# A change to a kernel

A Trainium2 kernel in Tile for eight cores. Each change is traced through the code before it is run; then its result is given, and at the end why.

## The inputs

From the reference program:

~~~python
kernel_name = 'mk_xattn_ffn_d1_seqx_r2_f5041a'
~~~

The reference program's inputs, by name, type and shape, before any split over the cores:

~~~text
x: bfloat16 [64, 512, 512]
ctx_1024: bfloat16 [64, 77, 512]
L0_xattn_Wq: bfloat16 [512, 16, 32]
L0_xattn_Wk: bfloat16 [512, 4, 32]
L0_xattn_Wv: bfloat16 [512, 4, 32]
L0_xattn_Wo: bfloat16 [32, 512]
L0_ffn_weight: bfloat16 [512, 512]
L0_ffn_bias: bfloat16 [512]
~~~

## The kernel

This version passes the check below.

~~~python
import numpy as np
import ml_dtypes
from contextlib import ExitStack
from concourse import mybir, bass
from concourse.libnrt import get_dma_mask_from_physical, PhysicalAddress, logical_to_physical_core_id
F = mybir.ActivationFunctionType
A = mybir.AluOpType
AX = mybir.AxisListType
E = mybir.EngineType
bf = mybir.dt.bfloat16
f16 = mybir.dt.float16
f32 = mybir.dt.float32
NB = 8
NSLOT = 5
NTOK = 77
OFF = 1536.0
CRED = 2
NPIECE = [4, 4, 4, 2, 1]
RD_LO, RD_HI = 1e-18, 1e18
LN127 = float(np.log(127.0))
def input_shard_spec():
    return {
        "x": (("core_a", "core_b", "hbm"), None, None),
        "ctx_1024": (("core_a", "core_b", "hbm"), None, None),
    }
def _tables():
    d = 32
    inv = 1.0 / 10000.0 ** (np.arange(0, d, 2, dtype=np.float32) / d)
    def tab(pos):
        ang = pos[None, :].astype(np.float32) * inv[:, None].astype(np.float32)
        ang = np.repeat(ang, 2, axis=0)
        ang = np.tile(ang, (4, 1))
        return np.cos(ang).astype(np.float32), np.sin(ang).astype(np.float32)
    pos = np.array([4 * p + j for j in range(4) for p in range(128)])
    cq, sq = tab(pos)
    ck, sk = tab(np.arange(NTOK))
    return np.concatenate([cq, sq], 1), np.concatenate([ck, sk], 1)
def kernel(tc, ins, outs):
    nc = tc.nc
    out = outs[0]
    x, ctx = ins["x"], ins["ctx_1024"]
    Wq, Wk, Wv, Wo = (ins["L0_xattn_" + n] for n in ("Wq", "Wk", "Wv", "Wo"))
    Wf, bias_in = ins["L0_ffn_weight"], ins["L0_ffn_bias"]
    V, S_, T, G, SY = nc.vector, nc.scalar, nc.tensor, nc.gpsimd, nc.sync
    tq, tk = _tables()
    d_tq = nc.inline_tensor(tq.astype(ml_dtypes.bfloat16), name="d_tq")
    d_tk = nc.inline_tensor(tk, name="d_tk")
    d_idb = nc.inline_tensor(np.eye(128, dtype=ml_dtypes.bfloat16), name="d_idb")
    d_id = nc.inline_tensor(np.eye(128, dtype=np.float32), name="d_id")
    inv_sqrt = 1.0 / np.sqrt(32.0)
    nc.scalar.preload_act_table_set("natural_log_exp_and_others")
    with ExitStack() as es:
        cp = es.enter_context(tc.sbuf_pool(name="c", bufs=1))
        pp = es.enter_context(tc.psum_pool(name="ps", bufs=1))
        p1s = es.enter_context(ExitStack())
        p1 = p1s.enter_context(tc.sbuf_pool(name="p1", bufs=1))
        wp = p1s.enter_context(tc.sbuf_pool(name="w", bufs=2))
        def aux(shape, dt=f32):
            return pp.tile(shape, dt, tag="fill", name="aux", bufs=1)
        def ps(shape, dt=f32, tag="ps"):
            return pp.tile(shape, dt, tag=tag, name="ps", bufs=2)
        xts = {}
        def load_x(b):
            t = wp.tile([128, 4, 512], bf, name="xin", bufs=9)
            SY.dma_start(out=t[:], in_=x[b].rearrange("(p j) e -> p j e", j=4))
            xts[b] = t
        idb = cp.tile([128, 128], bf, name="idb")
        SY.dma_start(out=idb[:], in_=d_idb[:, :])
        load_x(0)
        ctxs = p1.tile([128, 5, 512], bf, name="ctxs")
        cf = ctx.rearrange("b a e -> (b a) e")
        SY.dma_start(out=ctxs[:, 0:3, :], in_=cf[0:384].rearrange("(t p) e -> p t e", p=128))
        wk = p1.tile([128, 4, 4, 32], bf, name="wk")
        SY.dma_start(out=wk[:], in_=Wk.rearrange("(c p) h d -> p c h d", p=128))
        wq = p1.tile([128, 4, 4, 4, 32], bf, name="wq")
        SY.dma_start(out=wq[:].rearrange("p c k g d -> p c (k g d)"),
                     in_=Wq.rearrange("(c p) h d -> p c (h d)", p=128))
        tabk = p1.tile([128, 2, NTOK], f32, name="tabk")
        SY.dma_start(out=tabk[:].rearrange("p a n -> p (a n)"), in_=d_tk[:, :])
        tabb = p1.tile([128, 2, 512], bf, name="tabb")
        SY.dma_start(out=tabb[:].rearrange("p a n -> p (a n)"), in_=d_tq[:, :])
        load_x(1)
        wv = p1.tile([128, 4, 128], bf, name="wv")
        SY.dma_start(out=wv[:], in_=Wv.rearrange("(c p) h d -> p c (h d)", p=128))
        wo = p1.tile([128, 512], bf, name="wo")
        for h in range(4):
            SY.dma_start(out=wo[32 * h:32 * h + 32, :], in_=Wo[:, :])
        load_x(2)
        SY.dma_start(out=ctxs[:, 3, :], in_=cf[384:512])
        SY.dma_start(out=ctxs[0:104, 4, :], in_=cf[512:616])
        for b in range(3, NB):
            load_x(b)
        wfl = wp.tile([128, 4, 512], bf, tag="xin", name="wf", bufs=9)
        SY.dma_start(out=wfl[:], in_=Wf.rearrange("(c p) k -> p c k", p=128))
        idf = cp.tile([128, 128], f32, name="idf")
        SY.dma_start(out=idf[:], in_=d_id[:, :])
        lrow = cp.tile([97, 128], bf, name="lrow")
        rrow = cp.tile([97, 512], bf, name="rrow")
        G.memset(lrow[:], 0.0)
        G.memset(rrow[:], 0.0)
        G.memset(lrow[0:1, :], OFF)
        G.memset(lrow[32:33, :], OFF)
        SY.dma_start(out=rrow[64:65, :], in_=bias_in.rearrange("(o n) -> o n", o=1))
        eps = cp.tile([128, 1], f32, name="eps")
        offt = cp.tile([128, 1], f32, name="offt")
        zero = cp.tile([128, 1], f32, name="zero")
        V.memset(zero[:], 0.0)
        idh = cp.tile([128, 128], f16, name="idh")
        G.tensor_copy(idh[:], idf[:])
        ones = cp.tile([128, 128], f32, name="ones")
        G.memset(ones[:], 1.0)
        v1 = p1.tile([NTOK, NB, 4, 33], bf, name="v1")
        G.memset(v1[:, :, :, 32:33], 1.0)
        wkp = p1.tile([128, 4, 4, 16, 2], bf, name="wkp")
        wkv = wk[:].rearrange("p c h (i t) -> p (c h i) t", t=2)
        wkpv = wkp[:].rearrange("p c h i t -> p (c h i) t")
        wqa = p1.tile([128, 4, 4, 32], f32, name="wqa")
        wqb = p1.tile([128, 4, 4, 32], f32, name="wqb")
        wqs = p1.tile([128, 4, 128], bf, name="wqs")
        xhall = cp.tile([128, NB, 4, 512], bf, name="xh")
        xh = [xhall[:, b] for b in range(NB)]
        mv = cp.tile([128, NB, 4, 2], f32, name="mv")
        lnv = cp.tile([128, NB, 4], f32, name="lnv")
        rstd = cp.tile([128, NB, 4], f32, name="rstd")
        negm = p1.tile([128, NB, 4], f32, name="negm")
        def bn(b, j):
            st = wp.tile([128, 6], f32, name="st", bufs=8)
            V.bn_stats(st[:], xts[b][:, j, :])
            V.bn_aggr(mv[:, b, j, :], st[:])
        def rstd_(b, part=False):
            with tc.high_priority(offset=300):
                rstd__(b, part)
        def rstd__(b, part):
            S_.activation(lnv[:, b, :], mv[:, b, :, 1], F.Ln, bias=eps[:])
            S_.activation(rstd[:, b, :], lnv[:, b, :], F.Exp, scale=-0.5)
            n = 2 if part else 4
            V.tensor_scalar(negm[:, b, 0:n], mv[:, b, 0:n, 0], -1.0, None, A.mult)
        nmrs = cp.tile([128, NB, 4], f32, name="nmrs")
        def nmr_(b):
            V.tensor_tensor(nmrs[:, b, :], negm[:, b, :], rstd[:, b, :], A.mult)
        s12 = cp.tile([128, NB, 2, 4], f32, name="s12")
        def act_mean(b, js):
            for j in js:
                jk = wp.tile([128, 512], bf, name="jk", bufs=2)
                S_.activation(jk[:], xts[b][:, j, :], F.Identity, accum_out=s12[:, b, 0, j:j + 1])
            sl = slice(js[0], js[-1] + 1)
            V.tensor_scalar(mv[:, b, sl, 0], s12[:, b, 0, sl], 1.0 / 512, None, A.mult)
            V.tensor_scalar(negm[:, b, sl], s12[:, b, 0, sl], -1.0 / 512, None, A.mult)
        def act_var(b, js):
            for j in js:
                jk = wp.tile([128, 512], bf, name="jk", bufs=2)
                S_.activation(jk[:], xts[b][:, j, :], F.Square, bias=negm[:, b, j:j + 1], accum_out=s12[:, b, 1, j:j + 1])
            sl = slice(js[0], js[-1] + 1)
            V.tensor_scalar(mv[:, b, sl, 1], s12[:, b, 1, sl], 1.0 / 512, None, A.mult)
        def xhat(b, j, eng):
            if eng is S_:
                S_.activation(xh[b][:, j, :], xts[b][:, j, :], F.Identity, bias=nmrs[:, b, j:j + 1], scale=rstd[:, b, j:j + 1])
                return
            eng.tensor_scalar(xh[b][:, j, :], xts[b][:, j, :], negm[:, b, j:j + 1], rstd[:, b, j:j + 1], A.add, A.mult)
        ctxT = [p1.tile([128, 4, 384], bf, name="ctxT0"), p1.tile([128, 4, 308], bf, name="ctxT1")]
        kcall = p1.tile([128, 2, 308], bf, name="kc")
        kc = [kcall[:, hf, :] for hf in range(2)]
        ksall = p1.tile([128, 2, 308], bf, name="ks")
        ks = [ksall[:, hf, :] for hf in range(2)]
        ck = tabk[:, 0:1, :].broadcast_to([128, 4, NTOK])
        sk = tabk[:, 1:2, :].broadcast_to([128, 4, NTOK])
        wkpf = wkp[:].rearrange("p c h i t -> p c (h i t)")
        wkf = wk[:].rearrange("p c h d -> p c (h d)")
        def ctx_T(hf, cs_):
            for c in cs_:
                if hf == 0:
                    pt = ps([128, 384], bf)
                    for t in range(3):
                        T.transpose(pt[:, 128 * t:128 * t + 128], ctxs[:, t, 128 * c:128 * c + 128], idb[:])
                    S_.copy(ctxT[0][:, c, :], pt[:])
                else:
                    pt = aux([128, 2, 128], bf)
                    T.transpose(pt[:, 0, :], ctxs[:, 3, 128 * c:128 * c + 128], idb[:])
                    T.transpose(pt[:, 1, 0:104], ctxs[0:104, 4, 128 * c:128 * c + 128], idb[0:104, 0:104])
                    G.tensor_copy(ctxT[1][:, c, 0:76], ctxT[0][:, c, 308:384])
                    V.tensor_copy(ctxT[1][:, c, 76:308], pt[:].rearrange("p u t -> p (u t)")[:, 0:232])
        kts = {}
        def kproj_mm(hf, u):
            if u == 0:
                t1 = wp.tile([128, 4, 4, NTOK], bf, name="kt", bufs=1)
                kts[hf] = t1
            w_ = (wkf, wkpf)[u]
            kp = aux([128, 4, NTOK])
            for c in range(4):
                T.matmul(kp[:].rearrange("p b a -> p (b a)"), w_[:, c, :], ctxT[hf][:, c, 0:308], start=c == 0, stop=c == 3)
            kts[hf, u] = kp
        def kproj_rope(hf, u):
            kp, t1 = kts[hf, u], kts[hf]
            if hf == 1:
                kb = wp.tile([128, 4, NTOK], bf, name="kb", bufs=2)
                S_.copy(kb[:], kp[:])
                G.tensor_tensor(t1[:, 2 * u], kb[:], ck, A.mult)
                G.tensor_tensor(t1[:, 2 * u + 1], kb[:], sk, A.mult)
                if u == 1:
                    G.tensor_tensor(kc[hf].rearrange("p (b a) -> p b a", b=4), t1[:, 0], t1[:, 3], A.add)
                    G.tensor_tensor(ks[hf].rearrange("p (b a) -> p b a", b=4), t1[:, 1], t1[:, 2], A.subtract)
                return
            V.tensor_tensor(t1[:, 2 * u], kp[:], ck, A.mult)
            V.tensor_tensor(t1[:, 2 * u + 1], kp[:], sk, A.mult)
            if u == 1:
                V.tensor_tensor(kc[hf].rearrange("p (b a) -> p b a", b=4), t1[:, 0], t1[:, 3], A.add)
                V.tensor_tensor(ks[hf].rearrange("p (b a) -> p b a", b=4), t1[:, 1], t1[:, 2], A.subtract)
        def vproj(hf):
            vp = aux([NTOK, 4, 128])
            for bb in range(4):
                for c in range(4):
                    T.matmul(vp[:, bb, :], ctxT[hf][:, c, NTOK * bb:NTOK * bb + NTOK], wv[:, c, :], start=c == 0, stop=c == 3)
            S_.copy(v1[:, 4 * hf:4 * hf + 4, :, 0:32], vp[:].rearrange("p b (h d) -> p b h d", h=4))
        wbar4 = cp.tile([128, 1], bf, name="wbar4")
        woc = cp.tile([128, 512], bf, name="woc")
        def out_proj():
            wosum = p1.tile([128, 1], f32, name="wosum")
            wbar = p1.tile([128, 1], f32, name="wbar")
            S_.activation(woc[:], wo[:], F.Identity, accum_out=wosum[:])
            V.tensor_scalar(wbar[:], wosum[:], -0.25 / 512, None, A.mult)
            V.tensor_scalar(wbar4[:], wosum[:], 0.25 / 512, None, A.mult)
            S_.activation(woc[:], wo[:], F.Identity, bias=wbar[:], scale=0.25)
        oTall = cp.tile([128, NB, 512], bf, name="oT")
        oT = [oTall[:, b] for b in range(NB)]
        ymax = cp.tile([128, NB * 4], f32, name="ymax")
        ssq = cp.tile([128, NB * 4], f32, name="ssq")
        mu = cp.tile([128, NB, 4], f32, name="mu")
        def ymm(b, j, tag="y"):
            yp = pp.tile([128, 512], f32, tag=tag, name="yp", bufs=2)
            T.matmul(yp[:], idb[:], xh[b][:, j, :], start=True, stop=False)
            T.matmul(yp[:], oT[b][:, 128 * j:128 * j + 128], woc[:], start=False, stop=True)
            return yp
        st_ = {"wf": wfl}
        def filler(src, n):
            fill = aux([128, 256])
            with tc.high_priority(offset=-100000):
                for _ in range(n):
                    T.matmul(fill[:], idb[:], src, start=True, stop=True)
        def x_T(b, jj):
            if jj == 0:
                xT = wp.tile([128, 4, 4, 128], bf, name="xT", bufs=3)
                st_["xT", b] = xT
            pt = ps([128, 2, 4, 128], bf)
            for u in range(2):
                for c in range(4):
                    T.transpose(pt[:, u, c, :], xh[b][:, 2 * jj + u, 128 * c:128 * c + 128], idb[:])
            st_["xTp", b, jj] = pt
        def x_ev(b, jj, eng):
            pt, xT = st_["xTp", b, jj], st_["xT", b]
            dst = xT[:, :, 2 * jj:2 * jj + 2, :].rearrange("p c u t -> p u c t")
            if eng is S_:
                S_.copy(dst, pt[:])
            else:
                V.tensor_copy(dst, pt[:])
        def q_mm(b):
            xT = st_["xT", b]
            qp = ps([128, 512])
            for c in range(4):
                T.matmul(qp[:], wqs[:, c, :], xT[:, c].rearrange("p j t -> p (j t)"), start=c == 0, stop=c == 3)
            st_["qp", b] = qp
        def q_ev(b):
            qb = wp.tile([128, 512], bf, name="qb")
            S_.copy(qb[:], st_["qp", b][:])
            st_["qb", b] = qb
        def rope(b, eng):
            src = st_["qb", b] if ("qb", b) in st_ else st_["qp", b]
            qc = wp.tile([128, 512], bf, name="qc", bufs=3)
            qs = wp.tile([128, 512], bf, name="qs", bufs=3)
            eng.tensor_tensor(qc[:], src[:], tabb[:, 0, :], A.mult)
            eng.tensor_tensor(qs[:], src[:], tabb[:, 1, :], A.mult)
            st_["q", b] = (qc, qs)
        def score(b, hh):
            if hh == 0:
                P = wp.tile([NTOK, 4, 512], bf, name="P", bufs=3)
                st_["P", b] = P
            P = st_["P", b]
            qc, qs = st_["q", b]
            ksl = slice(NTOK * (b % 4), NTOK * (b % 4) + NTOK)
            sps = {}
            for h in hh, hh + 1:
                sp = sps[h] = pp.tile([NTOK, 512], f32, tag="s", name="sp", bufs=2)
                T.matmul(sp[:], kc[b // 4][32 * h:32 * h + 32, ksl], qc[32 * h:32 * h + 32, :], start=True, stop=False)
            for h in hh, hh + 1:
                T.matmul(sps[h][:], ks[b // 4][32 * h:32 * h + 32, ksl], qs[32 * h:32 * h + 32, :], start=False, stop=True)
            st_["sps", b, hh] = sps
        def expo(b, h):
            S_.activation(st_["P", b][:, h, :], st_["sps", b, h // 2 * 2][h][:], F.Exp, scale=inv_sqrt)
        def attv(b, k, tag="av", bufs=1):
            P = st_["P", b]
            if k == 0:
                ot = wp.tile([128, 4, 128], bf, name="ot")
                st_["ot", b] = ot
            ot = st_["ot", b]
            av = pp.tile([128, 8, 33], f32, tag=tag, name="av", bufs=bufs)
            for j in range(2):
                for h in range(4):
                    T.matmul(av[:, 4 * j + h, :], P[:, h, 256 * k + 128 * j:256 * k + 128 * j + 128], v1[:, b, h, :], start=True, stop=True)
            st_["av", b, k] = av
        rdall = p1.tile([128, NB, 4, 4], f32, name="rdall")
        def norm(b, k):
            for _ in norm_steps(b, k):
                pass
        def o_T(b):
            op = ps([128, 512], bf)
            for j in range(4):
                T.transpose(op[:, 128 * j:128 * j + 128], st_["ot", b][:, j, :], idb[:])
            st_["op", b] = op
        def oT_ev(b):
            V.tensor_copy(oT[b], st_["op", b][:])
        def ystat(b, j, tag="y"):
            if j == 0:
                y2 = wp.tile([128, 4, 512], bf, name="y2", bufs=3)
                st_["y2", b] = y2
            st_["yp", b, j] = ymm(b, j, tag)
        def ysq(b, j):
            S_.activation(st_["y2", b][:, j, :], st_["yp", b, j][:], F.Square, accum_out=ssq[:, 4 * b + j:4 * b + j + 1])
        def ytree(b, part=2):
            y2 = st_["y2", b]
            for n in (256, 128, 64, 32)[:1] if part == 0 else (128, 64, 32) if part == 1 else (256, 128, 64, 32):
                V.tensor_tensor(y2[:, :, 0:n], y2[:, :, 0:n], y2[:, :, n:2 * n], A.max)
            if part > 0:
                V.tensor_reduce(ymax[:, 4 * b:4 * b + 4], y2[:, :, 0:32], AX.X, A.max)
        def norm_steps(b, k):
            av, ot = st_["av", b, k], st_["ot", b]
            rd = rdall[:, b, 2 * k:2 * k + 2, :]
            V.reciprocal(rd.rearrange("p u h -> p (u h)"), av[:, :, 32])
            yield
            rd2 = wp.tile([128, 2, 4], f32, name="rd2")
            V.tensor_tensor(rd2[:], rd, rstd[:, b, 2 * k:2 * k + 2].unsqueeze(2).broadcast_to([128, 2, 4]), A.mult)
            yield
            V.tensor_tensor(ot[:, 2 * k:2 * k + 2, :].rearrange("p u (h d) -> p (u h) d", h=4), av[:, :, 0:32],
                            rd2[:].rearrange("p u h -> p (u h)").unsqueeze(2).broadcast_to([128, 8, 32]), A.mult)
            yield
        def omean(b):
            mp = aux([128, 4])
            for j in range(4):
                T.matmul(mp[:, j:j + 1], oT[b][:, 128 * j:128 * j + 128], wbar4[:], start=True, stop=True)
            S_.copy(mu[:, b, :], mp[:])
        chk = p1.tile([128, NB, 16], f32, name="chk")
        ok = p1.tile([128, 2], f32, name="ok")
        def guard(b0, b1, k):
            r = rdall[:, b0:b1].rearrange("p b u h -> p b (u h)")
            V.tensor_scalar(chk[:, b0:b1], r, RD_LO, None, A.is_ge)
            V.scalar_tensor_tensor(chk[:, b0:b1], r, RD_HI, chk[:, b0:b1], A.is_le, A.mult)
            V.tensor_reduce(ok[:, k:k + 1], chk[:, b0:b1], AX.XY, A.min)
        def guard_flag():
            ok1 = p1.tile([128, 1], f32, name="ok1")
            V.tensor_tensor(ok1[:], ok[:, 0:1], ok[:, 1:2], A.mult)
            fp_ = aux([1, 128])
            T.transpose(fp_[:], ok1[:], idf[:])
            flag = p1.tile([1, 1], mybir.dt.int32, name="flag")
            V.tensor_reduce(flag[:], fp_[:], AX.X, A.min)
            return flag
        def exact():
            with tc.For_i(0, NB) as b:
                xs = wp.tile([128, 1, 4, 512], bf, tag="xT", name="xs", bufs=3)
                V.tensor_copy(xs[:], xhall[:, bass.ds(b, 1)])
                kx = wp.tile([128, 2, 1, NTOK], bf, name="kx", bufs=1)
                for u, kk in enumerate((kcall, ksall)):
                    V.tensor_copy(kx[:, u], kk[:].rearrange("p h (b a) -> p (h b) a", a=NTOK)[:, bass.ds(b, 1), :])
                vx = wp.tile([NTOK, 1, 4, 33], bf, name="vx", bufs=1)
                V.tensor_copy(vx[:], v1[:, bass.ds(b, 1)])
                rx = wp.tile([128, 1, 4], f32, name="rx", bufs=1)
                V.tensor_copy(rx[:], rstd[:, bass.ds(b, 1), :])
                xT = wp.tile([128, 4, 4, 128], bf, tag="xT", name="xTe", bufs=3)
                for j in range(4):
                    pt = ps([128, 4, 128], bf)
                    for c in range(4):
                        T.transpose(pt[:, c, :], xs[:, 0, j, 128 * c:128 * c + 128], idb[:])
                    V.tensor_copy(xT[:, :, j, :], pt[:])
                qp = ps([128, 512])
                for c in range(4):
                    T.matmul(qp[:], wqs[:, c, :], xT[:, c].rearrange("p j t -> p (j t)"), start=c == 0, stop=c == 3)
                qb = wp.tile([128, 512], bf, tag="qb", name="qbe", bufs=2)
                S_.copy(qb[:], qp[:])
                qr = wp.tile([128, 2, 512], bf, name="qre", bufs=1)
                for u in 0, 1:
                    V.tensor_tensor(qr[:, u, :], qb[:], tabb[:, u, :], A.mult)
                P = wp.tile([NTOK, 4, 512], bf, tag="P", name="Pe", bufs=3)
                ot = wp.tile([128, 4, 128], bf, tag="ot", name="ote", bufs=2)
                for j in range(4):
                    jt = slice(128 * j, 128 * j + 128)
                    pe = wp.tile([128, 4, NTOK], bf, name="pe", bufs=1)
                    for h in range(4):
                        hs_ = slice(32 * h, 32 * h + 32)
                        sp = pp.tile([128, NTOK], f32, tag="s", name="se", bufs=2)
                        for u in 0, 1:
                            T.matmul(sp[:], qr[hs_, u, jt], kx[hs_, u, 0, :], start=u == 0, stop=u == 1)
                        rm = wp.tile([128, 1], f32, name="rm")
                        V.tensor_reduce(rm[:], sp[:], AX.X, A.max)
                        df = wp.tile([128, NTOK], f32, name="df")
                        V.tensor_scalar(df[:], sp[:], rm[:], None, A.subtract)
                        S_.activation(pe[:, h, :], df[:], F.Exp, scale=inv_sqrt)
                    pt = ps([NTOK, 4, 128], bf)
                    for h in range(4):
                        T.transpose(pt[:, h, :], pe[:, h, :], idb[:])
                    V.tensor_copy(P[:, :, jt], pt[:])
                    av = pp.tile([128, 4, 33], f32, tag="av", name="ave", bufs=1)
                    for h in range(4):
                        T.matmul(av[:, h, :], P[:, h, jt], vx[:, 0, h, :], start=True, stop=True)
                    rd = wp.tile([128, 4], f32, name="rde")
                    V.reciprocal(rd[:], av[:, :, 32])
                    V.tensor_scalar(rd[:], rd[:], rx[:, 0, j:j + 1], None, A.mult)
                    V.tensor_tensor(ot[:, j, :].rearrange("p (h d) -> p h d", h=4), av[:, :, 0:32],
                                    rd[:].unsqueeze(2).broadcast_to([128, 4, 32]), A.mult)
                op = ps([128, 512], bf)
                for j in range(4):
                    T.transpose(op[:, 128 * j:128 * j + 128], ot[:, j, :], idb[:])
                os_ = wp.tile([128, 1, 512], bf, name="ose", bufs=1)
                V.tensor_copy(os_[:, 0, :], op[:])
                V.tensor_copy(oTall[:, bass.ds(b, 1), :], os_[:])
                sy = wp.tile([128, 3, 1, 4], f32, name="sye", bufs=1)
                y2 = wp.tile([128, 512], bf, tag="jk", name="y2e", bufs=2)
                mp = aux([128, 4])
                for j in range(4):
                    yp = pp.tile([128, 512], f32, tag="y", name="ype", bufs=2)
                    T.matmul(yp[:], idb[:], xs[:, 0, j, :], start=True, stop=False)
                    T.matmul(yp[:], os_[:, 0, 128 * j:128 * j + 128], woc[:], start=False, stop=True)
                    S_.activation(y2[:], yp[:], F.Square, accum_out=sy[:, 1, 0, j:j + 1])
                    V.tensor_reduce(sy[:, 0, 0, j:j + 1], y2[:], AX.X, A.max)
                    T.matmul(mp[:, j:j + 1], os_[:, 0, 128 * j:128 * j + 128], wbar4[:], start=True, stop=True)
                V.tensor_copy(sy[:, 2, 0, :], mp[:])
                V.tensor_copy(ymax[:, bass.ds(b * 4, 4)], sy[:, 0, 0, :])
                V.tensor_copy(ssq[:, bass.ds(b * 4, 4)], sy[:, 1, 0, :])
                V.tensor_copy(mu[:, bass.ds(b, 1), :], sy[:, 2])
        wt = cp.tile([128, 4, 512], bf, name="wt")
        ws = cp.tile([128, 1], f32, name="ws")
        rws = cp.tile([128, 1], f32, name="rws")
        wff = {}
        def ffn_a():
            wab = p1.tile([128, 512], bf, name="wab")
            acc = p1.tile([128, 4], f32, name="acc")
            wff["acc"] = acc
            for k in range(4):
                S_.activation(wab[:], st_["wf"][:, k, :], F.Abs, accum_out=acc[:, k:k + 1])
        def ffn_b():
            acc1 = p1.tile([128, 1], f32, name="acc1")
            V.tensor_reduce(acc1[:], wff["acc"][:], AX.X, A.add)
            sp = aux([128, 1])
            T.matmul(sp[:], ones[:], acc1[:], start=True, stop=True)
            V.tensor_scalar(ws[:], sp[:], 1.0 / 262144, None, A.mult)
            V.reciprocal(rws[:], ws[:])
            thr = p1.tile([128, 2], f32, name="thr")
            V.tensor_scalar(thr[:, 0:1], ws[:], 0.5, None, A.mult)
            V.tensor_scalar(thr[:, 1:2], ws[:], -0.5, None, A.mult)
            wff["thr"] = thr
            wff["ta"] = p1.tile([128, 4, 512], bf, name="ta")
            wff["tb"] = p1.tile([128, 4, 512], bf, name="tb")
        def ffn_c(k):
            ta, tb, thr = wff["ta"], wff["tb"], wff["thr"]
            (V if k > 0 else G).tensor_scalar(ta[:, k, :], st_["wf"][:, k, :], thr[:, 0:1], None, A.is_gt)
            (V if k > 0 else G).tensor_scalar(tb[:, k, :], st_["wf"][:, k, :], thr[:, 1:2], None, A.is_lt)
            (V if k > 0 else G).tensor_tensor(ta[:, k, :], ta[:, k, :], tb[:, k, :], A.subtract)
        def ffn_d(kc_):
            pt = aux([128, 512], bf)
            for oc in range(4):
                T.transpose(pt[:, 128 * oc:128 * oc + 128], wff["ta"][:, oc, 128 * kc_:128 * kc_ + 128], idb[:])
            if kc_ % 2:
                S_.copy(wt[:, kc_, :], pt[:])
            else:
                V.tensor_copy(wt[:, kc_, :], pt[:])
        def ffn_e():
            onesb = p1.tile([128, 1], bf, name="onesb")
            G.memset(onesb[:], 1.0)
            sp2 = aux([1, 512])
            for kc_ in range(4):
                T.matmul(sp2[:], onesb[:], wt[:, kc_, :], start=kc_ == 0, stop=kc_ == 3)
            S_.mul(rrow[0:1, :], sp2[:], -1.0)
            V.scalar_tensor_tensor(rrow[32:33, :], sp2[:], -1.0, rrow[0:1, :], A.mult, A.subtract)
        zt = p1.tile([128, 256], bf, name="zt")
        V.memset(zt[:], 0.0)
        ms = es.enter_context(ExitStack())
        ms.enter_context(tc.manual_schedule(engines={E.PE, E.Activation, E.DVE, E.Pool}))
        def filler(n):
            fill = aux([128, 256])
            for _ in range(n):
                T.matmul(fill[:], zt[:, 0:128], zt[:], start=True, stop=True)
        V.memset(eps[:], 1e-5)
        V.memset(offt[:], OFF)
        G.tensor_scalar(wkpv[:, :, 0:1], wkv[:, :, 1:2], -1.0, 0.0, A.mult, A.add)
        G.tensor_copy(wkpv[:, :, 1:2], wkv[:, :, 0:1])
        G.tensor_tensor(wqa[:], wq[:, :, :, 0, :], wq[:, :, :, 1, :], A.add)
        def yfill(n, src=None):
            fl = pp.tile([128, 256], f32, tag="y", name="fl", bufs=2)
            with tc.high_priority(offset=-150):
                for _ in range(n):
                    T.matmul(fl[:], zt[:, 0:128], zt[:] if src is None else src, start=True, stop=True)
        def reload(b):
            pass
        def run(*fs):
            for f in fs:
                if f is not None:
                    f()
        def nsteps(b, k):
            g_ = norm_steps(b, k) if 0 <= b < NB else None
            return [(lambda: next(g_)) if g_ is not None else None] * 3
        G.tensor_tensor(wqb[:], wq[:, :, :, 2, :], wq[:, :, :, 3, :], A.add)
        filler(14)
        for j in range(4):
            bn(0, j)
        ctx_T(0, [0, 1])
        rstd_(0)
        nmr_(0)
        ctx_T(0, [2, 3])
        xhat(0, 0, V)
        xhat(0, 1, V)
        xhat(0, 2, S_)
        xhat(0, 3, S_)
        reload(0)
        kproj_mm(0, 0)
        x_T(0, 0)
        x_ev(0, 0, S_)
        kproj_rope(0, 0)
        bn(1, 0)
        x_T(0, 1)
        x_ev(0, 1, V)
        V.tensor_tensor(wqs[:].rearrange("p c (h d) -> p c h d", h=4), wqa[:], wqb[:], A.add)
        kproj_mm(0, 1)
        act_mean(1, [2, 3])
        q_mm(0)
        kproj_rope(0, 1)
        act_var(1, [2, 3])
        q_ev(0)
        rope(0, V)
        vproj(0)
        ms.close()
        yfill(8)
        bn(1, 1)
        rstd_(1, True)
        nmr_(1)
        for j in range(4):
            xhat(1, j, (G, G, S_, S_)[j])
        reload(1)
        for i in range(NB):
            hs, hv, hy, ht = i < NB, 0 <= i - 1 < NB, 0 <= i - 2 < NB, i - 3 >= 0
            hx, hb = i + 2 < NB, i + 3 < NB
            if i > 0 and i + 1 < NB:
                q_ev(i + 1)
            if hs:
                score(i, 0)
            if i == 1:
                kproj_mm(1, 0)
                kproj_rope(1, 0)
                kproj_mm(1, 1)
                kproj_rope(1, 1)
            if ht:
                ytree(i - 3, 0)
            if hs:
                expo(i, 0)
                expo(i, 1)
            if i == 0:
                for k in 0, 1:
                    x_T(1, k)
                    x_ev(1, k, (S_, V)[k])
                q_mm(1)
                q_ev(1)
                rope(1, V)
                out_proj()
                for j in range(4):
                    bn(2, j)
                rstd_(2)
                nmr_(2)
            if i + 2 < NB:
                for j in range(4):
                    xhat(i + 2, j, S_ if i == 0 and j >= 2 else G)
                reload(i + 2)
            if i > 0 and i + 1 < NB:
                rope(i + 1, V)
            n0, n1 = nsteps(i - 1, 0), nsteps(i - 1, 1)
            if hv:
                attv(i - 1, 0)
            run(n0[0])
            if hb:
                bn(i + 3, 0)
            run(n0[1])
            if hb:
                bn(i + 3, 1)
            run(n0[2])
            if ht:
                ytree(i - 3, 1)
            if hy:
                ystat(i - 2, 0)
                ysq(i - 2, 0)
            if hs:
                score(i, 2)
                expo(i, 2)
                expo(i, 3)
            if hy:
                ystat(i - 2, 1)
                ysq(i - 2, 1)
            if hx:
                x_T(i + 2, 0)
                x_ev(i + 2, 0, S_)
            if hv:
                attv(i - 1, 1)
            run(n1[0])
            if hb:
                bn(i + 3, 2)
            run(n1[1])
            if hb:
                bn(i + 3, 3)
                rstd_(i + 3)
            run(n1[2])
            if hy:
                ystat(i - 2, 2)
                ysq(i - 2, 2)
            if hx:
                x_T(i + 2, 1)
                x_ev(i + 2, 1, V)
            if hy:
                ystat(i - 2, 3)
                ysq(i - 2, 3)
            if hv:
                o_T(i - 1)
                oT_ev(i - 1)
            if hx:
                q_mm(i + 2)
            if hv:
                omean(i - 1)
            if i < 2:
                yfill(14)
            if i == 0:
                ctx_T(1, [0, 1, 2, 3])
            if i == 2:
                vproj(1)
            if i == 2:
                ffn_a()
                ffn_b()
                ffn_c(0)
            if i == 3:
                ffn_c(1)
            if i == 4:
                ffn_c(2)
                ffn_c(3)
            if i == 5:
                for k in range(4):
                    ffn_d(k)
                ffn_e()
        L = NB - 1
        with tc.high_priority():
            attv(L, 0)
            attv(L, 1, "ps", 2)
            norm(L, 0)
            norm(L, 1)
            o_T(L)
            oT_ev(L)
        for j in range(4):
            ystat(L - 1, j)
            ysq(L - 1, j)
        ytree(L - 2)
        for j in range(4):
            ystat(L, j, ("y", "s")[j % 2])
            ysq(L, j)
            V.tensor_reduce(ymax[:, 4 * L + j:4 * L + j + 1], st_["yp", L, j][:], AX.X, A.max, apply_absolute_value=True)
        guard(0, L, 0)
        guard(L, NB, 1)
        flag = guard_flag()
        ytree(L - 1)
        V.tensor_tensor(ymax[:, 4 * L:], ymax[:, 4 * L:], ymax[:, 4 * L:], A.mult)
        omean(L)
        every = cp.tile([1, 8, 1], f32, name="every")
        var2 = cp.tile([128, 32], f32, name="var2")
        std = cp.tile([128, NB, 4], f32, name="std")
        stdf = std[:].rearrange("p b j -> p (b j)")
        rstdf = rstd[:].rearrange("p b j -> p (b j)")
        rs2 = cp.tile([128, 32], f32, name="rs2")
        mu1 = cp.tile([128, 32], f32, name="mu1")
        rv2 = cp.tile([128, 32], f32, name="rv2")
        am = cp.tile([128, 32], f32, name="am")
        am1 = cp.tile([128, 1], f32, name="am1")
        mine = cp.tile([1, 1], f32, name="mine")
        lnv2 = cp.tile([128, 32], f32, name="lnv2")
        S_.activation(std[:], lnv[:], F.Exp, scale=0.5)
        V.tensor_tensor(rs2[:], rstdf, rstdf, A.mult)
        V.tensor_scalar(rs2[:], rs2[:], 1e-5, None, A.mult)
        def chain():
            V.scalar_tensor_tensor(var2[:], ssq[:], 1.0 / 512, rs2[:], A.mult, A.add)
            V.reciprocal(rv2[:], var2[:])
            V.tensor_tensor(am[:], ymax[:], rv2[:], A.mult)
            V.tensor_reduce(am1[:], am[:], AX.X, A.max)
            tp = ps([1, 128])
            T.transpose(tp[:], am1[:], idf[:])
            V.tensor_reduce(mine[:], tp[:], AX.X, A.max)
            V.tensor_tensor(mu1[:], mu[:].rearrange("p b j -> p (b j)"), stdf, A.mult)
            V.tensor_tensor(mu1[:], mu1[:], mv[:, :, :, 0].rearrange("p b j -> p (b j)"), A.add)
            S_.activation(lnv2[:], var2[:], F.Ln)
        chain()
        safe = nc.values_load(flag[0:1, 0:1], min_val=0, max_val=1)
        with tc.If(safe == 0):
            exact()
            chain()
        def p2r(t):
            b, j = t // 4, t % 4
            yp = ymm(b, j)
            r = cp.tile([128, 512], bf, name="r", bufs=4)
            S_.activation(r[:], yp[:], F.Identity, bias=mu1[:, t:t + 1], scale=stdf[:, t:t + 1])
            st_["p2", t] = [yp, r]
        def p2q(t):
            q16 = cp.tile([128, 512], f16, name="q16", bufs=3)
            S_.activation(q16[:], st_["p2", t][0][:], F.Identity, bias=offt[:], scale=g[:, t:t + 1])
            st_["p2", t][0] = q16
        m_all = cp.tile([1, 1], f32, name="m_all")
        for t in range(2):
            p2r(t)
        p1s.close()
        p2 = es.enter_context(tc.sbuf_pool(name="p2", bufs=1, reuse_waits="tile"))
        land = [[p2.tile([128, 7, 2048 // n], bf, name=f"land{s}_{j}") for j in range(n)] for s, n in enumerate(NPIECE)]
        with tc.collective(replica_groups=[list(range(8))], shared_outs=[every[:]], sems=1) as cc:
            cc.remote_dma_broadcast_einops(every[:], mine[:], remote_sem=cc.sems[0], repeat="R p f -> S p R f")
            cc.wait_inc(cc.sems[0], 16, acquire=[every[:]])
        with tc.collective(replica_groups=[list(range(8))], shared_outs=[l[:] for s in land for l in s],
                           sems=sum(NPIECE) + 2 * (NB - NSLOT)) as cc:
            V.tensor_reduce(m_all[:], every[:].rearrange("p r f -> p (r f)"), AX.X, A.max)
            mb = ps([128, 1])
            T.matmul(mb[:], ones[0:1, :], m_all[:], start=True, stop=True)
            lnm = cp.tile([128, 1], f32, name="lnm")
            S_.activation(lnm[:], mb[:], F.Ln)
            hb = cp.tile([128, 1], f32, name="hb")
            V.tensor_scalar(hb[:], lnm[:], -0.5, LN127, A.mult, A.add)
            g = cp.tile([128, 32], f32, name="g")
            S_.activation(g[:], lnv2[:], F.Exp, bias=hb[:], scale=-0.5)
            isc = cp.tile([128, 2], f32, name="isc")
            S_.activation(isc[:, 0:1], hb[:], F.Exp, scale=-1.0)
            S_.activation(isc[:, 1:2], hb[:], F.Exp)
            cs = cp.tile([128, 1], f32, name="cs")
            V.tensor_tensor(cs[:], isc[:, 0:1], ws[:], A.mult)
            V.scalar_tensor_tensor(lrow[64:65, :], ones[64:65, :], isc[64:65, 1:2], rws[64:65, 0:1].broadcast_to([1, 128]), A.mult, A.mult)
            def p2b(t):
                q16, r = st_["p2", t]
                qp = ps([128, 4, 128], f16)
                for c in range(4):
                    T.transpose(qp[:, c, :], q16[:, 128 * c:128 * c + 128], idh[:])
                qT = cp.tile([128, 4, 128], f16, name="qT", bufs=3)
                V.tensor_scalar(qT[:], qp[:], OFF + 127, OFF - 128, A.min, A.max)
                st_["qT", t] = qT
            def p2c(t):
                b, j = t // 4, t % 4
                qT = st_["qT", t]
                fp = pp.tile([128, 512], f32, tag="s", name="fp", bufs=2)
                for c in range(4):
                    T.matmul(fp[:], qT[:, c, :], wt[:, c, :], start=c == 0, stop=False)
                T.matmul(fp[:], lrow[:], rrow[:], start=False, stop=True)
                V.scalar_tensor_tensor(stg[b][:, j, :], fp[:], cs[:], st_["p2", t][1][:], A.mult, A.add)
            stg = xh
            NT = 4 * NB
            for t in range(NT + 2):
                if 2 <= t < NT:
                    p2r(t)
                if t < NT:
                    p2q(t)
                if 0 <= t - 1 < NT:
                    p2b(t - 1)
                if 0 <= t - 2 < NT:
                    p2c(t - 2)
            ov = out.rearrange("b (p j) e -> b p (j e)", j=4)
            oj = out.rearrange("(r b) (p j) e -> p r b j e", b=NB, j=4)
            sems = list(cc.sems)
            arr = [[sems.pop(0) for _ in range(n)] for n in NPIECE] + [[sems.pop(0)] for _ in range(NB - NSLOT)]
            credit = sems
            with tc.manual_schedule(engines={E.Pool, E.SP}):
                for arm in tc.SwitchCoreId([E.Pool, E.SP], n=256):
                    rank = arm.logical % 8
                    base = arm.logical - rank
                    root = logical_to_physical_core_id(base, int(arm) // 128, trn_type="TRN2")
                    if rank != 0:
                        pa = PhysicalAddress.from_phys(root)
                        mask = get_dma_mask_from_physical(arm.pa.phys, root)
                        for b in range(NB):
                            if b >= NSLOT:
                                cc.wait_inc(credit[b - NSLOT], CRED, block_collective=True)
                            pieces = land[b % NSLOT]
                            w = 2048 // len(pieces)
                            for k, ld in enumerate(pieces):
                                src = stg[b].rearrange("p j e -> p (j e)")[:, k * w:k * w + w]
                                cc.remote_dma(ld[:, rank - 1, :], src, remote_sem=arr[b][k if b < NSLOT else 0],
                                              pid=pa.pnc, routing_id=pa.rid, dma_engine_mask=mask)
                    else:
                        tot = 0
                        for r_ in range(1, 8):
                            ph = logical_to_physical_core_id(base + r_, int(arm) // 128, trn_type="TRN2")
                            tot += bin(get_dma_mask_from_physical(ph, root)).count("1")
                        cc.wait_entry_barrier(synchronizes=[])
                        for b in range(NB):
                            pieces = land[b % NSLOT]
                            n = len(pieces)
                            w = 4 // n
                            if b >= NSLOT:
                                SY.dma_start(out=ov[b], in_=stg[b].rearrange("p j e -> p (j e)"))
                                cc.wait_inc(arr[b][0], tot * n, acquire=[l[:] for l in pieces])
                            for k in range(n):
                                if b < NSLOT:
                                    SY.dma_start(out=ov[b][:, k * w * 512:(k + 1) * w * 512],
                                                 in_=stg[b][:, k * w:(k + 1) * w, :].rearrange("p j e -> p (j e)"))
                                    cc.wait_inc(arr[b][k], tot, acquire=[pieces[k][:]])
                                if n == 4:
                                    SY.dma_start(out=oj[:, 1:8, b, k, :], in_=pieces[k][:])
                                else:
                                    for r_ in range(1, 8):
                                        SY.dma_start(out=ov[8 * r_ + b][:, k * w * 512:(k + 1) * w * 512], in_=pieces[k][:, r_ - 1, :])
                            if b + NSLOT < NB:
                                up = cc.remote_sem_update_broadcast(credit[b], release=[l[:] for l in pieces])
                                assert up is None or up.ins.remote_sem_inc() == 8 * CRED
                        for k in range(NB - NSLOT):
                            cc.wait_inc(credit[k], CRED, block_collective=True)
~~~

## The check

Each version is built for the chip and then run in the instruction-level simulator with its race detector on. The run must end, and the outputs must be finite and agree with the reference within bounds. A version can fail by a data race, a semaphore race, a deadlock, NaN or inf, wrong values, a read of memory that it has not written, or a refusal by the build. The simulator fills memory that was never written with NaN and refuses most reads of bytes that still belong to an earlier tile. Tile gives a tile its slot at its first write; tiles of one tag take their slots in the order in which the code first writes them, while other ready work may be reordered; a deadlock over slots is found when the kernel is built. The race detector takes semaphore waits and drains, with what follows from them, as order. Queue order serves between TensorE's matmuls and transposes, except in the row-tile case below; on another engine it does not order a compute instruction's write after an earlier compute instruction's read, whatever the distance. It also counts as data races, when nothing orders them, two engines on one PSUM bank and 32-partition quadrant, reads included; two matmuls from different row tiles of one tiling mode into one bank and quadrant; and two Pool instructions in which different Q7 cores both read or both write the same 16 partitions, the cores being counted from each operand's start partition. A wait on an engine's compute instruction covers its earlier compute instructions. Most reads of SBUF or PSUM bytes last written under another tensor's name are refused, padding included.

## Change 1, to the kernel above

~~~diff
--- before.py
+++ after.py
@@ -60,13 +60,16 @@
         def ps(shape, dt=f32, tag="ps"):
             return pp.tile(shape, dt, tag=tag, name="ps", bufs=2)
         xts = {}
-        def load_x(b):
+        def load_x(b, n=1):
             t = wp.tile([128, 4, 512], bf, name="xin", bufs=9)
-            SY.dma_start(out=t[:], in_=x[b].rearrange("(p j) e -> p j e", j=4))
+            xv = x[b].rearrange("(p j) e -> p j e", j=4)
+            for k in range(n):
+                sl = slice(4 // n * k, 4 // n * (k + 1))
+                SY.dma_start(out=t[:, sl, :], in_=xv[:, sl, :])
             xts[b] = t
         idb = cp.tile([128, 128], bf, name="idb")
+        load_x(0, 4)
         SY.dma_start(out=idb[:], in_=d_idb[:, :])
-        load_x(0)
         ctxs = p1.tile([128, 5, 512], bf, name="ctxs")
         cf = ctx.rearrange("b a e -> (b a) e")
         SY.dma_start(out=ctxs[:, 0:3, :], in_=cf[0:384].rearrange("(t p) e -> p t e", p=128))
@@ -77,9 +80,9 @@
                      in_=Wq.rearrange("(c p) h d -> p c (h d)", p=128))
         tabk = p1.tile([128, 2, NTOK], f32, name="tabk")
         SY.dma_start(out=tabk[:].rearrange("p a n -> p (a n)"), in_=d_tk[:, :])
+        load_x(1)
         tabb = p1.tile([128, 2, 512], bf, name="tabb")
         SY.dma_start(out=tabb[:].rearrange("p a n -> p (a n)"), in_=d_tq[:, :])
-        load_x(1)
         wv = p1.tile([128, 4, 128], bf, name="wv")
         SY.dma_start(out=wv[:], in_=Wv.rearrange("(c p) h d -> p c (h d)", p=128))
         wo = p1.tile([128, 512], bf, name="wo")
@@ -225,8 +228,9 @@
         ymax = cp.tile([128, NB * 4], f32, name="ymax")
         ssq = cp.tile([128, NB * 4], f32, name="ssq")
         mu = cp.tile([128, NB, 4], f32, name="mu")
-        def ymm(b, j, tag="y"):
-            yp = pp.tile([128, 512], f32, tag=tag, name="yp", bufs=2)
+        def ymm(b, j, tag="y", bufs=2, yp=None):
+            if yp is None:
+                yp = pp.tile([128, 512], f32, tag=tag, name="yp", bufs=bufs)
             T.matmul(yp[:], idb[:], xh[b][:, j, :], start=True, stop=False)
             T.matmul(yp[:], oT[b][:, 128 * j:128 * j + 128], woc[:], start=False, stop=True)
             return yp
@@ -511,17 +515,17 @@
         x_T(0, 0)
         x_ev(0, 0, S_)
         kproj_rope(0, 0)
-        bn(1, 0)
+        V.tensor_tensor(wqs[:].rearrange("p c (h d) -> p c h d", h=4), wqa[:], wqb[:], A.add)
         x_T(0, 1)
         x_ev(0, 1, V)
-        V.tensor_tensor(wqs[:].rearrange("p c (h d) -> p c h d", h=4), wqa[:], wqb[:], A.add)
         kproj_mm(0, 1)
-        act_mean(1, [2, 3])
         q_mm(0)
         kproj_rope(0, 1)
+        act_mean(1, [2, 3])
+        q_ev(0)
         act_var(1, [2, 3])
-        q_ev(0)
         rope(0, V)
+        bn(1, 0)
         vproj(0)
         ms.close()
         yfill(8)
@@ -673,6 +677,27 @@
         S_.activation(std[:], lnv[:], F.Exp, scale=0.5)
         V.tensor_tensor(rs2[:], rstdf, rstdf, A.mult)
         V.tensor_scalar(rs2[:], rs2[:], 1e-5, None, A.mult)
+        def p2y(t, yp=None, tag="y", bufs=2):
+            st_["p2", t] = [ymm(t // 4, t % 4, tag, bufs, yp), None]
+        def p2r(t, r=None):
+            if r is None:
+                r = cp.tile([128, 512], bf, name="r", bufs=4)
+            S_.activation(r[:], st_["p2", t][0][:], F.Identity, bias=mu1[:, t:t + 1], scale=stdf[:, t:t + 1])
+            st_["p2", t][1] = r
+        def mean():
+            V.tensor_tensor(mu1[:], mu[:].rearrange("p b j -> p (b j)"), stdf, A.mult)
+            V.tensor_tensor(mu1[:], mu1[:], mv[:, :, :, 0].rearrange("p b j -> p (b j)"), A.add)
+        fill2 = pp.tile([128, 256], f32, tag="fill", name="fill2", bufs=1)
+        def warm(n):
+            for _ in range(n):
+                T.matmul(fill2[:], idb[:], xh[0].rearrange("p j e -> p (j e)")[:, 0:256], start=True, stop=True)
+        mean()
+        p2y(0)
+        p2r(0)
+        p2y(1)
+        p2r(1)
+        p2y(2, tag="av", bufs=1)
+        warm(6)
         def chain():
             V.scalar_tensor_tensor(var2[:], ssq[:], 1.0 / 512, rs2[:], A.mult, A.add)
             V.reciprocal(rv2[:], var2[:])
@@ -681,27 +706,23 @@
             tp = ps([1, 128])
             T.transpose(tp[:], am1[:], idf[:])
             V.tensor_reduce(mine[:], tp[:], AX.X, A.max)
-            V.tensor_tensor(mu1[:], mu[:].rearrange("p b j -> p (b j)"), stdf, A.mult)
-            V.tensor_tensor(mu1[:], mu1[:], mv[:, :, :, 0].rearrange("p b j -> p (b j)"), A.add)
             S_.activation(lnv2[:], var2[:], F.Ln)
         chain()
         safe = nc.values_load(flag[0:1, 0:1], min_val=0, max_val=1)
         with tc.If(safe == 0):
             exact()
+            mean()
+            for t in range(3):
+                yp, r = st_["p2", t]
+                p2y(t, yp)
+                if r is not None:
+                    p2r(t, r)
             chain()
-        def p2r(t):
-            b, j = t // 4, t % 4
-            yp = ymm(b, j)
-            r = cp.tile([128, 512], bf, name="r", bufs=4)
-            S_.activation(r[:], yp[:], F.Identity, bias=mu1[:, t:t + 1], scale=stdf[:, t:t + 1])
-            st_["p2", t] = [yp, r]
         def p2q(t):
             q16 = cp.tile([128, 512], f16, name="q16", bufs=3)
             S_.activation(q16[:], st_["p2", t][0][:], F.Identity, bias=offt[:], scale=g[:, t:t + 1])
             st_["p2", t][0] = q16
         m_all = cp.tile([1, 1], f32, name="m_all")
-        for t in range(2):
-            p2r(t)
         p1s.close()
         p2 = es.enter_context(tc.sbuf_pool(name="p2", bufs=1, reuse_waits="tile"))
         land = [[p2.tile([128, 7, 2048 // n], bf, name=f"land{s}_{j}") for j in range(n)] for s, n in enumerate(NPIECE)]
@@ -710,9 +731,11 @@
             cc.wait_inc(cc.sems[0], 16, acquire=[every[:]])
         with tc.collective(replica_groups=[list(range(8))], shared_outs=[l[:] for s in land for l in s],
                            sems=sum(NPIECE) + 2 * (NB - NSLOT)) as cc:
+            warm(8)
             V.tensor_reduce(m_all[:], every[:].rearrange("p r f -> p (r f)"), AX.X, A.max)
             mb = ps([128, 1])
             T.matmul(mb[:], ones[0:1, :], m_all[:], start=True, stop=True)
+            warm(8)
             lnm = cp.tile([128, 1], f32, name="lnm")
             S_.activation(lnm[:], mb[:], F.Ln)
             hb = cp.tile([128, 1], f32, name="hb")
@@ -744,6 +767,8 @@
             stg = xh
             NT = 4 * NB
             for t in range(NT + 2):
+                if 2 < t < NT:
+                    p2y(t)
                 if 2 <= t < NT:
                     p2r(t)
                 if t < NT:
~~~

### Trace

1. Hunks in diff order.
 - Loads: `load_x` takes `n`. `load_x(0, 4)` makes four DMAs into slices of one `xin` tile and moves ahead of `idb`; `load_x(1)` moves ahead of `tabb`.
 - `ymm` gains `bufs` and `yp`, so a caller can pass in an existing PSUM tile.
 - Manual section: the `wqs` add moves up, `bn(1, 0)` moves down, `act_mean`, `act_var` and `q_ev` change places.
 - Before `chain`: new `p2y`, `p2r`, `mean`, `fill2`, `warm`, followed by calls that fill tags `y` (two tiles), `av` (one) and `fill` (one).
 - `chain` loses the `mu1` lines. The `If` gains `mean()` and a loop that rewrites three PSUM tiles and two `r` tiles. The old two-trip `p2r` loop after the `If` goes.
 - The second collective gains two `warm(8)`; the final loop gains `p2y(t)` for t > 2.

2. Loads. With n=4, `slice(4 // n * k, 4 // n * (k + 1))` gives 0:1, 1:2, 2:3 and 3:4, so all of `t[:, 0:4, :]` is written. With n=1 it gives 0:4. `xv[:, sl, :]` has the matching shape [128, 1, 512]. `xin` tiles are still first written in the order x0, x1, ..., x7, wf: nine tiles for nine slots. `idb` still has its DMA before its first reader in program order. Nothing is left unwritten.

3. Manual section. Does the fixed order on each engine form a cycle?
 - Vector now runs `kproj_rope(0, 0)`, the `wqs` add, `x_ev(0, 1)`, `kproj_rope(0, 1)`, the two scalings of `act_mean`, the one of `act_var`, `rope(0)`, `bn(1, 0)`.
 - The `wqs` add needs `wqa` and `wqb`, both written by Pool earlier in the code. `q_mm(0)` reads `wqs` and comes after the add.
 - ACT runs `x_ev(0, 0)`, the two Identity sums, `q_ev(0)`, the two Square sums, then the copy of `vproj`. The Square sums need `negm[:, 1, 2:4]`, written by Vector after `kproj_rope(0, 1)`, which needs only `kproj_mm(0, 1)`.
 - `fill`, bufs=1: the second `kp` waits for `kproj_rope(0, 0)`, and `vproj` waits for `kproj_rope(0, 1)`. Both are earlier on Vector. `ps`, bufs=2: `qp` waits for `x_ev(0, 0)`, earlier on ACT.
 - `bn(1, 0)` still precedes `rstd_(1, True)`, which reads `mv[:, 1, 0, 1]`. No cycle appears here.

4. PSUM budget. Tags `fill` 1, `ps` 2, `y` 2, `s` 2 and `av` 1 make 8 bank-sized slots, and the Trainium skill's PSUM page gives 8 banks per partition. The new tiles reuse these tags with the same counts: `p2y(2, tag="av", bufs=1)` agrees with `attv`'s `bufs=1`, `fill2` with `aux`. A [128, 512] f32 tile is 2 KiB, one bank. There is no growth, so every new tile has to share slots with the older users.

5. The new calls before `chain`. `mean()` reads `mu`, complete after `omean(L)`, and `mv` and `std`, both written. `p2y(0)` and `p2y(1)` take both `y` slots after the `ystat` tiles are released by `ysq` and the reduce. `p2r(0)` and `p2r(1)` read them. `p2y(2)` takes the `av` slot, which `norm` on the last `av`-tagged tile has released. `warm(6)` writes `fill2` after `omean(L)`'s `mp` is copied out. Up to this point every slot can be had.

6. When are those tiles released? A tile's release depends on all of its accessors. For `yp` of t=0 and t=1 the last one is `p2q(t)`, `S_.activation(q16[:], st_["p2", t][0][:], ...)`, in the final loop after both collectives. For t=2 it is also `p2q(2)`, with `p2r(2)` before it. For `fill2` it is the last `warm(8)` in the second collective. So across `with tc.If(safe == 0)` both `y` slots and the only `av` slot are occupied.

7. What does the `If` body ask for? `exact()` allocates:
 - `av = pp.tile([128, 4, 33], f32, tag="av", name="ave", bufs=1)`, first written by the matmul into `av[:, h, :]`;
 - `mp = aux([128, 4])`, tag `fill`, bufs=1;
 - `yp = pp.tile([128, 512], f32, tag="y", name="ype", bufs=2)`.
 On the first body trip, j=0, `xs`, `pt`, `qp` and `sp` come from `xT`, `ps` and `s`, which earlier readers free. Then `ave` needs the `av` slot held by t=2's tile. Its release needs `p2q(2)`, which stands after the `If`.

8. Could the scheduler run `p2q(2)` before the `If`? `p2q` reads `g`, made from `hb`, from `lnm`, from `m_all`, from `every`, filled by the broadcast of `mine`; `mine` and `lnv2` are rewritten by the `chain()` inside the `If`. So `p2q` depends on the `If`. The block is also scheduled as one unit, with nothing from outside interleaved. Besides, the body itself touches the tile after `exact()`: `p2y(t, yp)` writes the same `yp` objects again, so even inside the block the release must come after `exact()`.

9. Might the overwrite with `start=True` in `p2y(t, yp)` let the old bytes go early? It writes the same tile object and allocates nothing, and the slot goes with the tile from first write to last accessor. Likewise `ype` needs a `y` slot while t=0 and t=1 hold both. That makes two separate cycles, neither dependent on the run-time value of `safe`, because slots are assigned when the kernel is built and the body is traced whatever the flag will be.

10. How did the earlier version leave room? There `p2r` called `ymm` only after the `If`, so no `y`, `av` or `fill` tile was live across it. The move of these calls ahead of the `If` is what creates the overlap.

11. Remaining places. `p2r(2)` in the final loop finds `st_["p2", 2]` with r None and makes a new `r`; t=3 onwards gets `p2y(t)` first. `r` has bufs=4, with r0 and r1 held across the `If`, where nothing else uses that tag. `warm` reads `xh[0]` before `p2c` overwrites it as `stg`, an ordinary tracked dependency. Rewriting `yp` and `r` inside the `If` gives right values for a recomputed `oT` and `mu1`. No further fault shows.

12. Weighing. The slot cycles of `av` and `y` are certain on every schedule and are met at build time, before any simulated instruction. `ave` waits for t=2's tile, whose last readers wait for the block that holds `ave`; `ype` repeats the pattern. The forecast is a slot deadlock reported when the kernel is built.

Verdict before the run: it deadlocks (chance of passing: 4 in 100).

### Result

The version deadlocked.

~~~text
concourse.bass_interp.DeadlockException: Deadlock detected!
Tile ave_1650 (needed by I-1553, BassTileLoopBlock from kernel.py::359) is waiting for a slot of tag 'av' of pool 'ps' (bufs=1); all of that tag's slots are held by yp_1521.
If the tiles on a line above must be live at the same time, raise bufs= for their tag or give some of them another tag.
Core 0 deadlocked waiting for tile slot ave_1650 (space=PSUM, bytes=262144, tag=Some("av_ps_99")) in instruction I-1553
Core 0, ins I-1842, InstTensorTensor from kernel.py::688 deadlocked waiting for instruction I-1841, InstTensorCopy from kernel.py::429 to complete in instruction I-1842
Core 0, ins I-1843, InstTensorTensor from kernel.py::689 deadlocked waiting for instruction I-1842, InstTensorTensor from kernel.py::688 to complete in instruction I-1843
Core 0, ins I-1845, InstMatmult from kernel.py::235 deadlocked waiting for instruction I-1810, InstTensorCopy from kernel.py::415 to complete in instruction I-1845
Core 0, ins I-1846, InstActivation from kernel.py::685 deadlocked waiting for instruction I-1843, InstTensorTensor from kernel.py::689 to complete in instruction I-1846
Core 0, ins I-1846, InstActivation from kernel.py::685 deadlocked waiting for instruction I-1845, InstMatmult from kernel.py::235 to complete in instruction I-1846
Core 0, ins I-1848, InstMatmult from kernel.py::235 deadlocked waiting for instruction I-1810, InstTensorCopy from kernel.py::415 to complete in instruction I-1848
Core 0, ins I-1849, InstActivation from kernel.py::685 deadlocked waiting for instruction I-1848, InstMatmult from kernel.py::235 to complete in instruction I-1849
Core 0, ins I-1849, InstActivation from kernel.py::685 deadlocked waiting for instruction I-1843, InstTensorTensor from kernel.py::689 to complete in instruction I-1849
~~~

## Trying a fix

Steps 6 to 9 found it: `ave_1650` lacks the `av` slot that `yp_1521`, the tile of t=2, keeps. The message names only that tag; `ype` meets the same cycle. The body must take slots free across the `If`: tags `s` and `ps`, without enlarging PSUM.

~~~diff
--- before.py
+++ after.py
@@ -400,5 +400,5 @@
                         T.transpose(pt[:, h, :], pe[:, h, :], idb[:])
                     V.tensor_copy(P[:, :, jt], pt[:])
-                    av = pp.tile([128, 4, 33], f32, tag="av", name="ave", bufs=1)
+                    av = pp.tile([128, 4, 33], f32, tag="s", name="ave", bufs=2)
                     for h in range(4):
                         T.matmul(av[:, h, :], P[:, h, jt], vx[:, 0, h, :], start=True, stop=True)
@@ -416,7 +416,7 @@
                 sy = wp.tile([128, 3, 1, 4], f32, name="sye", bufs=1)
                 y2 = wp.tile([128, 512], bf, tag="jk", name="y2e", bufs=2)
-                mp = aux([128, 4])
+                mp = ps([128, 4])
                 for j in range(4):
-                    yp = pp.tile([128, 512], f32, tag="y", name="ype", bufs=2)
+                    yp = pp.tile([128, 512], f32, tag="s", name="ype", bufs=2)
                     T.matmul(yp[:], idb[:], xs[:, 0, j, :], start=True, stop=False)
                     T.matmul(yp[:], os_[:, 0, 128 * j:128 * j + 128], woc[:], start=False, stop=True)
~~~

`ave` and `ype` now rotate with `se` through two `s` slots, each read out inside the body; `mp` holds one `ps` slot after `op`. No tile held across the `If` uses either tag, and the total stays at eight banks. Row-tile matmuls of `se` now share banks with full-height ones, but the reads between them order these. The remaining risk is a fault hidden in the reordered manual section or late warm matmuls, which looks small. Chance of passing: 86 in 100.

The patched version passed the check.

The run confirms that moving `ave` and `ype` to `s` and `mp` to `ps` cures the slot deadlock for the check; the patched version was not run on a chip. All early calls of the change stay. "must take slots free across the `If`" is too strong: `exact()` could write the held tiles, which it does not need kept. No run tested the `ype` and `mp` moves alone. The code shows no other place to mend.

## Why change 1 failed

A tag has as many slots as its `bufs`, and a tile keeps its slot from its first write to its last accessor. The message and `bufs=1` in the code give the rule for `av`. A block that is scheduled as one unit cannot wait for a slot whose holder is read only after it, by work that depends on the block. Before the change, the tiles of these tags that are allocated outside the `If` ended before it or began after it, so `ave`, `ype` and `mp` found free slots inside it.

On a chip. The build stops while the instructions are being ordered, so no program exists and nothing reaches a chip.

The trace in hindsight. The forecast was right, by the reported cause: steps 6 to 8 decided it.

Step 3 says `kproj_rope(0, 1)` "needs only `kproj_mm(0, 1)`"; it also reads `ck`, `sk` and the products `t1[:, 0]` and `t1[:, 1]` of `kproj_rope(0, 0)`, earlier on Vector, so no cycle follows.

Step 6 places the final loop "after both collectives"; it stands inside the second collective, which is still after the `If`, so the conclusion holds.

Step 10 puts the overlap on "The move of these calls"; `fill2` and `warm` are new, not moved.

The result confirms the `av` cycle. The `y` cycle of step 9 is not named by it. The patched version still holds the tiles of `av` and `y` across the block, but `exact()` there no longer asks for either of them.

To carry over. When a change allocates a tile before a conditional block and uses it afterwards, list the tags and `bufs` that the block itself allocates, rare fallback arm included, and check that each tag keeps as many free slots as the block needs while the outer tiles live.
